# A change to a kernel

A Trainium2 kernel in raw Bass. Each change is traced through the code before it is run; then its result is given, and at the end why.

## The inputs

From the reference program:

~~~python
kernel_name = 'mk_flamingo_gated_d1_seqx_r8_8b3bd0'
~~~

The reference program's inputs, by name, type and shape:

~~~text
x: float32 [2, 256, 256]
ctx_512: float32 [2, 512, 64]
g_xattn: float32 [1]
g_ffn: float32 [1]
L0_xattn_Wq: float32 [256, 256]
L0_xattn_Wkv_expand: float32 [512, 64]
L0_xattn_Wout: float32 [256, 256]
L0_ffn_router_weight: float32 [64, 256]
L0_ffn_gate_up_proj: float32 [64, 256, 192]
L0_ffn_down_proj: float32 [64, 96, 256]
~~~

## The kernel

This version passes the check below. Parts that the changes do not touch are left out, as marked.

~~~python
from contextlib import ExitStack
import concourse.bass as bass
from concourse import mybir
ALU = mybir.AluOpType
ACT = mybir.ActivationFunctionType
AX = mybir.AxisListType
F32 = mybir.dt.float32
BF16 = mybir.dt.bfloat16
F32R = mybir.dt.float32r
U32 = mybir.dt.uint32
P = 128
B, S, H = 2, 256, 256
NH, HD, L = 16, 16, 64
E, I, TOPK, CAP = 64, 96, 8, 128
TILES = B * S // P
QT = S // P
KC = H // P
HP = 32
GROUPS = NH * HD // P
RESERVED = 32
HEADS = B * NH
EPS = 1e-5
BIG = 1e30
WORK = 4352
IDS = 5
XE_RING = Y_RING = 4
XE_SEMS = 8
XE_FIRST = 12
EARLY = 46
NO_TOKEN = TILES * P
NO_ROW = EARLY * CAP
CHUNK = 4
SCORES = 4
ROWS = TILES * TOPK
FIRST_SLOTS = 4
def slots_until(s):
    if s < -1:
        return FIRST_SLOTS
    return min(E, FIRST_SLOTS + 2 + s + (s + 1) // 3)
def slots_of(s):
    return range(slots_until(s - 1), slots_until(s))
def flamingo_moe(nc, x, ctx_kv, g_xattn, g_ffn, wq, wkv, wout, router, gate_up, down, out):
    with ExitStack() as stack:
        def sb(name, shape, dt=F32):
            return stack.enter_context(nc.sbuf_tensor(name, shape, dt))
        def sem(name):
            return stack.enter_context(nc.semaphore(name))
        bank = [stack.enter_context(nc.psum_tensor(f"bank{i}", [P, 512], F32)) for i in range(8)]
        xn2_dram = nc.dram_tensor("xn2_dram", (TILES * P + 1, H), F32, kind="Internal").ap()
        ye_dram = nc.dram_tensor("ye_dram", (EARLY * CAP + 1, H), F32, kind="Internal").ap()
        gate_w = sb("gate_w", [P, E, KC * 2 * I])
        down_w = sb("down_w", [I, E, H])
        x_sb = sb("x_sb", [P, TILES, H])
        xn = sb("xn", [P, TILES, H])
        ident = sb("ident", [P, P])
        mask = sb("mask", [P, 3 * P])
        slot1 = sb("slot1", [P, P], BF16)
        earlier = sb("earlier", [P, P], BF16)
        ones = sb("ones", [P, P], BF16)
        tokens = sb("tokens", [P, TILES * P])
# ... lines 61 to 72 left out
        place1 = sb("place1", [P, TILES, E])
        slot_token = sb("slot_token", [P, E], U32)
        slot_weight = sb("slot_weight", [P, E])
        row8 = sb("row8", [P, ROWS], U32)
        router_sb = sb("router_sb", [E, H])
        rT = sb("rT", [P, KC, E])
        expert_far = sb("expert_far", [P, EARLY])
        xe = sb("xe", [P, XE_RING, H])
        scatter = sb("scatter", [P, TILES * P], F32R)
        y_high = sb("y_high", [P, H], F32R)
        y_low = sb("y_low", [P, H], F32R)
        zero_row = sb("zero_row", [1, H])
        work = sb("work", [P, WORK])
        def carver(tensor, words):
            used = [0]
            def take(n, dt=F32, parts=P):
                a = tensor[0:parts, used[0]:used[0] + n]
                used[0] += n
                assert used[0] <= words
                return a if dt == F32 else a.bitcast(dt)
            return take
        take = carver(gate_w[:, RESERVED:E, :].rearrange("p e n -> p (e n)"), (E - RESERVED) * KC * 2 * I)
        qT = take(GROUPS * B * S).rearrange("p (g t) -> p g t", g=GROUPS)
        kT = take(NH * B * S).rearrange("p (h t) -> p h t", h=NH)
        v_sb = take(TILES * NH * HP).rearrange("p (t h w) -> p t h w", t=TILES, w=HP)
        xnT = take(KC * B * S).rearrange("p (k t) -> p k t", k=KC)
        take = carver(xe[:].rearrange("p r n -> p (r n)"), XE_RING * H)
        wqT = take(KC * H).rearrange("p (k n) -> p k n", k=KC)
        ctxT = take(B * S, parts=L)
        take = carver(work, WORK)
        wq_sb = take(KC * H).rearrange("p (o i) -> p o i", o=KC)
        wkv_sb = take(4 * L).rearrange("p (r l) -> p r l", r=4)
        ctx_sb = take(TILES * L).rearrange("p (t l) -> p t l", t=TILES)
        wout_sb = take(KC * H).rearrange("p (o i) -> p o i", o=KC)
        wout_pad = take(KC * NH * HP).rearrange("p (o h d) -> p o h d", o=KC, d=HP)
        wkT = take(H, parts=L)
        wvT = take(H, parts=L)
        take(H)
        woT = take(4 * H).rearrange("p (g n) -> p g n", g=4)
        take = carver(work, WORK)
        take(4 * S)
        score = [take(3 * P) for _ in range(SCORES)]
        probT = [take(3 * P) for _ in range(2)]
        take = carver(work, WORK)
        attT = take(4 * S).rearrange("p (g t) -> p g t", g=4)
        xn2T = [take(KC * P).rearrange("p (k t) -> p k t", k=KC) for _ in range(2)]
        take = carver(work, WORK)
        onehot = [take(TILES * P // 2, BF16).rearrange("p (t s) -> p t s", t=TILES) for _ in range(2)]
# ... lines 121 to 124 left out
        hT = [take(P, parts=I) for _ in range(2)]
# ... lines 126 to 135 left out
        take = carver(work, WORK)
        take(TILES * P)
        out_t = take(KC * TILES * P).rearrange("p (k t) -> p k t", k=KC)
        used_gates = gate_w[:].rearrange("p e n -> p (e n)")
        def used_up(word):
            return (word - 1) // (KC * 2 * I) + 1
        def xe_of(e):
            if e < XE_FIRST:
                slot = e % XE_SEMS
                return (xe[:, slot, :] if slot < XE_RING else xn[:, slot - XE_RING, :]), 0
            at = (e - XE_FIRST) * H
            return used_gates[:, at:at + H], used_up(at + H)
        def c_of(n):
            at = (E - XE_FIRST + n) * H
            return used_gates[:, at:at + H], used_up(at + H)
        x_in, wq_in, ctx_in, wkv_in, wout_in, router_in, gates_in = (
            sem(n) for n in ("x_in", "wq_in", "ctx_in", "wkv_in", "wout_in", "router_in", "gates_in"))
        gate_w_in, gate_w_late_in, down_w_in = sem("gate_w_in"), sem("gate_w_late_in"), sem("down_w_in")
        ident_built, eps_built, v_padded, consts = sem("ident_built"), sem("eps_built"), sem("v_padded"), sem("consts")
# ... lines 155 to 164 left out
        probT_act, probT_dve, pv_done = (sem(n) for n in ("probT_act", "probT_dve", "pv_done"))
        attT_done, projected, x1_done = (sem(n) for n in ("attT_done", "projected", "x1_done"))
# ... lines 167 to 170 left out
        onehot_done, slots_mm, slots_done, rows_ready = (
            sem(n) for n in ("onehot_done", "slots_mm", "slots_done", "rows_ready"))
        xe_in = [sem(f"xe_in{i}") for i in range(XE_SEMS)]
        xe_turned, xeT_done, gu_mm, silu_done, hid_done, hid_turned, hT_done, y_mm, y_done = (
            sem(n) for n in ("xe_turned", "xeT_done", "gu_mm", "silu_done", "hid_done", "hid_turned",
                             "hT_done", "y_mm", "y_done"))
        y_out = [sem(f"y_out{i}") for i in range(Y_RING)]
        y_high_done, y_low_done, scatter_done, scattered = (
            sem(n) for n in ("y_high_done", "y_low_done", "scatter_done", "scattered"))
        zero_built, zero_stored = sem("zero_built"), sem("zero_stored")
        out_t0_done, out_t1_done, out_turned = sem("out_t0_done"), sem("out_t1_done"), sem("out_turned")
        c_in = [sem(f"c_in{i}") for i in range(TILES)]
        added, out_done, stored = sem("added"), sem("out_done"), sem("stored")
        dve_step = sem("dve_step")
        n_consts = [0]
        x_tiles = x.rearrange("b (t p) h -> p (b t) h", p=P)
        out_tiles = out.rearrange("b (t p) h -> p (b t) h", p=P)
        block = stack.enter_context(nc.Block())
        @block.sync
        def _(sp):
            sp.dma_start(x_sb[:], x_tiles).then_inc(x_in, 16)
            sp.dma_start(wkv_sb, wkv.rearrange("(r p) l -> p r l", p=P)).then_inc(wkv_in, 16)
            for b in range(B):
                sp.dma_start(ctx_sb[:, QT * b:QT * b + QT, :],
                             ctx_kv[b, 0:S, :].rearrange("(t p) l -> p t l", p=P)).then_inc(ctx_in, 16)
            sp.dma_start(wq_sb, wq.rearrange("(o p) i -> p o i", p=P)).then_inc(wq_in, 16)
            sp.dma_start(gates[:, 0:1], g_xattn.partition_broadcast(P)).then_inc(gates_in, 16)
            sp.dma_start(gates[:, 1:2], g_ffn.partition_broadcast(P)).then_inc(gates_in, 16)
            sp.dma_start(wout_sb[:], wout.rearrange("(o p) i -> p o i", p=P)).then_inc(wout_in, 16)
            sp.dma_start(router_sb[:], router).then_inc(router_in, 16)
            def load_gate(e, signal):
                sp.dma_start(gate_w[:, e:e + CHUNK, :],
                             gate_up[e:e + CHUNK].rearrange("e (p c) f -> p e (c f)", c=KC)).then_inc(signal, 16)
            for e in range(0, E, CHUNK):
                if e < RESERVED:
                    load_gate(e, gate_w_in)
                sp.dma_start(down_w[:, e:e + CHUNK, :],
                             down[e:e + CHUNK].rearrange("e i h -> i e h")).then_inc(down_w_in, 16)
            sp.wait_ge(zero_built, 1)
            sp.dma_start(xn2_dram[NO_TOKEN:NO_TOKEN + 1, :], zero_row[:]).then_inc(zero_stored, 16)
            sp.dma_start(ye_dram[NO_ROW:NO_ROW + 1, :], zero_row[:]).then_inc(zero_stored, 16)
            sp.wait_ge(pv_done, HEADS)
            for t in range(TILES):
                sp.wait_ge(xn2_done, t + 1)
                sp.dma_start(xn2_dram[t * P:t * P + P, :], xn[:, t, :]).then_inc(xn2_stored, 16)
            late = RESERVED
            for e in range(EARLY):
                sp.wait_ge(y_done, e + 1)
                sp.dma_start(ye_dram[e * CAP:e * CAP + CAP, :], y_sb[e % Y_RING]).then_inc(y_out[e % Y_RING], 16)
                if e % 2 == 0 and late < E:
                    load_gate(late, gate_w_late_in)
# ... lines 222 to 228 left out
        def _(pool):
            def const(ins):
                n_consts[0] += 1
                ins.then_inc(consts, 1)
# ... lines 233 to 259 left out
            def count_up(out, pattern, base, per_partition):
                const(pool.iota(out, pattern=pattern, base=base, channel_multiplier=per_partition,
                                allow_small_or_imprecise_dtypes=True))
            count_up(slot1[:], [[1, P]], 1, 0)
            count_up(ids[:, :, :, 0], [[0, TILES], [0, E]], 0, 1)
            count_up(ids[:, :, :, 1], [[P, TILES], [0, E]], -NO_TOKEN, 0)
            count_up(tokens[:], [[1, TILES * P]], 0, 0)
            count_up(expert_far[:], [[-CAP, EARLY]], NO_ROW, 0)
            pool.memset(zero_row[:], 0.0).then_inc(zero_built, 1)
            for n in range(HEADS):
                pool.wait_ge(inverted, n + 1)
                for qt, cols in enumerate((slice(0, P), slice(P, 3 * P))):
                    part = score[n % SCORES][:, cols]
                    pool.tensor_scalar(part, part, rrec[:, n, qt:qt + 1], 1.0, ALU.mult, ALU.mult).then_inc(scaled, 1)
            pool.wait_ge(zero_stored, 32)
            pool.wait_ge(xn2_stored, 16 * TILES)
            last_token, last_row = pool.to_reg(NO_TOKEN), pool.to_reg(NO_ROW)
            for e in range(E):
                rows, free_after = xe_of(e)
                pool.wait_ge(slots_done, e + 1)
                if e >= XE_SEMS:
                    pool.wait_ge(xe_in[e % XE_SEMS], 16 * (e // XE_SEMS))
                if XE_SEMS <= e < XE_FIRST:
                    pool.wait_ge(xe_turned, e - XE_SEMS + 1)
                if free_after:
                    pool.wait_ge(gu_mm, free_after)
                pool.indirect_dma_start(
                    out=rows, out_offset=None, in_=xn2_dram,
                    in_offset=bass.IndirectOffsetOnAxis(ap=slot_token[:, e:e + 1], axis=0),
                    bounds_check=last_token, oob_is_err=False).then_inc(xe_in[e % XE_SEMS], 16)
            for r in range(Y_RING):
                pool.wait_ge(y_out[r], 16 * len(range(r, EARLY, Y_RING)))
            pool.wait_ge(rows_ready, 1)
            for c in range(ROWS):
                t, k = c % TILES, c // TILES
                rows, free_after = c_of(c)
                pool.wait_ge(gu_mm, free_after)
                if k:
                    pool.wait_ge(c_in[t], 16 * k)
                pool.indirect_dma_start(
                    out=rows, out_offset=None, in_=ye_dram,
                    in_offset=bass.IndirectOffsetOnAxis(ap=row8[:, t * TOPK + k:t * TOPK + k + 1], axis=0),
                    bounds_check=last_row, oob_is_err=False).then_inc(c_in[t], 16)
        @block.tensor
        def _(pe):
            def turn_blocks(pairs, signal):
                for src, d in pairs:
                    k, m = src.shape
                    last = nc.tensor.transpose(d, src, ident[0:k, 0:k])
                last.then_inc(signal, 1)
            pe.wait_ge(ident_built, 2)
            pe.wait_ge(wkv_in, 16)
# ... lines 312 to 350 left out
            def scores(n):
                b, h = n // NH, n % NH
                g, j = h // (NH // GROUPS), n % 4
                if n >= 4:
                    pe.wait_ge(masked, 2 * (n - 3))
                nc.tensor.matmul(bank[j][:, 0:P], qT[:, g, b * S:b * S + P], kT[:, h, b * S:b * S + P],
                                 start=True, stop=True)
                nc.tensor.matmul(bank[j][:, P:3 * P], qT[:, g, b * S + P:b * S + S], kT[:, h, b * S:b * S + S],
                                 start=True, stop=True).then_inc(scored, 1)
            def turn_probs(n):
                pe.wait_ge(scaled, 2 * n + 2)
                if n >= 2:
                    pe.wait_ge(probT_act if n % 2 == 0 else probT_dve, (n - 2) // 2 + 1)
                for c in range(3):
                    last = nc.tensor.transpose(bank[4 + n % 2][:, c * P:c * P + P],
                                               score[n % SCORES][:, c * P:c * P + P], ident[:])
                last.then_inc(probs_turned, 1)
            def turn_of(group):
                return group + (group > QT * 2)
            def values(n):
                b, h = n // NH, n % NH
                group, j = n // 4, n % 4
                pe.wait_ge(probT_act if n % 2 == 0 else probT_dve, n // 2 + 1)
                if j == 0:
                    turn = turn_of(group)
                    if turn == 7:
                        pe.wait_ge(x1_done, QT)
                    elif turn >= 2:
                        pe.wait_ge(attT_done, group - 1 if turn < 6 else group)
                o = bank[6 + turn_of(group) % 2]
                rows = slice(HP * j, HP * j + HP)
                pt = probT[n % 2]
                nc.tensor.matmul(o[rows, 0:S], v_sb[:, QT * b, h, :], pt[:, 0:2 * P], start=True, stop=False,
                                 skip_group_check=True)
                nc.tensor.matmul(o[rows, P:S], v_sb[:, QT * b + 1, h, :], pt[:, 2 * P:3 * P], start=False,
                                 stop=True, skip_group_check=True).then_inc(pv_done, 1)
            def project(b):
                pe.wait_ge(attT_done, 4 * (b + 1))
                for qt in range(QT):
                    for g in range(4):
                        last = nc.tensor.matmul(bank[7][:, qt * H:qt * H + H], attT[:, g, qt * P:qt * P + P],
                                                woT[:, g, :], start=(g == 0), stop=(g == 3))
                last.then_inc(projected, 1)
            for i in range(HEADS + 4):
                if i < HEADS:
                    scores(i)
                if 0 <= i - 3 < HEADS:
                    turn_probs(i - 3)
                if i >= 4:
                    values(i - 4)
                if i - 4 == NH + 1:
                    project(0)
            project(1)
            pe.wait_ge(consts, n_consts[0])
            pe.wait_ge(masked, 2 * HEADS)
            for t in range(TILES):
# ... lines 407 to 423 left out
            def find_slots(e):
                pe.wait_ge(onehot_done, e + 1)
                if e:
                    pe.wait_ge(slots_done, e)
                for t in range(TILES):
                    last = nc.tensor.matmul(bank[0][:, 0:IDS], onehot[e % 2][:, t, :], ids[:, t, e, :],
                                            start=(t == 0), stop=(t == TILES - 1))
                last.then_inc(slots_mm, 1)
            def turn_rows(e):
                pe.wait_ge(xe_in[e % XE_SEMS], 16 * (e // XE_SEMS) + 16)
                if e:
                    pe.wait_ge(xeT_done, e)
                rows = xe_of(e)[0].rearrange("s (p c) -> s c p", c=KC)
                for c in range(KC):
                    last = nc.tensor.transpose(bank[1][:, c * P:c * P + P], rows[:, c, :], ident[:])
                last.then_inc(xe_turned, 1)
            def gate_up_of(e):
                if e == RESERVED:
                    pe.wait_ge(gate_w_late_in, 16 * ((E - RESERVED) // CHUNK))
                pe.wait_ge(xeT_done, e + 1)
                if e >= 2:
                    pe.wait_ge(hid_done, e - 1)
                for c in range(KC):
                    last = nc.tensor.matmul(bank[3 + e % 2][:, 0:2 * I], xeT[e % 2][:, c, :],
                                            gate_w[:, e, c * 2 * I:(c + 1) * 2 * I], start=(c == 0), stop=(c == KC - 1))
                last.then_inc(gu_mm, 1)
            def scatter_late(e):
                pe.wait_ge(scatter_done, e - EARLY + 1)
                pe.wait_ge(y_high_done, e - EARLY + 1)
                pe.wait_ge(y_low_done, e - EARLY + 1)
                if e == EARLY:
                    pe.wait_ge(rows_ready, 1)
                for k in range(KC):
                    for part in (y_high, y_low):
                        last = nc.tensor.matmul(bank[6 + k][:], part[:, k * P:k * P + P], scatter[:],
                                                start=(e == EARLY and part is y_high),
                                                stop=(e == E - 1 and part is y_low))
                last.then_inc(scattered, 1)
            def down_of(e):
                pe.wait_ge(hT_done, e + 1)
                if e > EARLY:
                    pe.wait_ge(y_high_done, e - EARLY)
                    pe.wait_ge(y_low_done, e - EARLY)
                elif e:
                    pe.wait_ge(y_done, e)
                nc.tensor.matmul(bank[2][:, 0:H], hT[e % 2], down_w[:, e, :], start=True, stop=True).then_inc(y_mm, 1)
            def turn_hidden(e):
                pe.wait_ge(hid_done, e + 1)
                if e:
                    pe.wait_ge(hT_done, e)
                nc.tensor.transpose(bank[5][0:I, 0:P], hid[e % 2], ident[:]).then_inc(hid_turned, 1)
            for e in range(FIRST_SLOTS):
                find_slots(e)
            for s in range(-1, E + 3):
                found = list(slots_of(s))
                if found:
                    find_slots(found[0])
# ... lines 481 to 483 left out
                    gate_up_of(s)
                if found[1:]:
                    find_slots(found[1])
                if EARLY <= s - 3:
                    scatter_late(s - 3)
                if 0 <= s - 2 < E:
                    down_of(s - 2)
                if 0 <= s - 1 < E:
# ... lines 492 to 500 left out
        def _(act):
# ... lines 502 to 526 left out
            for i in range(HEADS + 5):
# ... lines 528 to 533 left out
                n = i - 3
                if 0 <= n < HEADS and n % 2 == 0:
                    act.wait_ge(probs_turned, n + 1)
                    if n >= 2:
                        act.wait_ge(pv_done, n - 1)
                    copy(probT[0], bank[4][:, 0:3 * P]).then_inc(probT_act, 1)
                if i >= 8 and i % 4 == 0:
                    group = i // 4 - 2
                    act.wait_ge(pv_done, 4 * group + 4)
                    if group >= 4:
                        act.wait_ge(projected, 1)
                    turn = group + (group > QT * 2)
                    copy(attT[:, group % 4, :], bank[6 + turn % 2][:, 0:S]).then_inc(attT_done, 1)
            act.wait_ge(var_done, 2)
            nc.scalar.activation(std[:], mv[:, :, 1], ACT.Sqrt, bias=eps[:]).then_inc(std_done, 1)
# ... lines 549 to 555 left out
            for s in range(-1, E + 3):
                if s + 1 < E:
                    e = s + 1
                    act.wait_ge(xe_turned, e + 1)
                    if e >= 2:
                        act.wait_ge(gu_mm, e - 1)
                    copy(xeT[e % 2].rearrange("p k t -> p (k t)"), bank[1][:, 0:KC * P]).then_inc(xeT_done, 1)
                if 0 <= s < E:
                    e = s
                    act.wait_ge(gu_mm, e + 1)
                    if e >= 2:
                        act.wait_ge(hid_done, e - 1)
                    nc.scalar.activation(sil[e % 2], bank[3 + e % 2][:, 0:I], ACT.Silu).then_inc(silu_done, 1)
                if 0 <= s - 2 < E:
                    e = s - 2
                    act.wait_ge(y_mm, e + 1)
                    if e >= EARLY:
                        if e > EARLY:
                            act.wait_ge(scattered, e - EARLY)
                        nc.scalar.activation(y_high[:], bank[2][:, 0:H], ACT.Copy,
                                             scale=slot_weight[:, e:e + 1]).then_inc(y_high_done, 1)
                    else:
                        if e >= Y_RING:
                            act.wait_ge(y_out[e % Y_RING], 16 * (e // Y_RING))
                        nc.scalar.activation(y_sb[e % Y_RING], bank[2][:, 0:H], ACT.Copy,
                                             scale=slot_weight[:, e:e + 1]).then_inc(y_done, 1)
                if 0 <= s - 1 < E:
                    e = s - 1
                    act.wait_ge(hid_turned, e + 1)
                    if e >= 2:
                        act.wait_ge(y_mm, e - 1)
                    copy(hT[e % 2], bank[5][0:I, 0:P]).then_inc(hT_done, 1)
            for r in range(Y_RING):
                act.wait_ge(y_out[r], 16 * len(range(r, EARLY, Y_RING)))
            act.wait_ge(scattered, E - EARLY)
            for half in range(2):
                cols = slice(half * 2 * P, half * 2 * P + 2 * P)
                copy(out_t[:, 0, cols], bank[6][:, cols]).then_inc(out_t0_done, 1)
        @block.vector
        def _(dve):
            v = nc.vector
            steps = [0]
            def then(ins):
                steps[0] += 1
                ins.then_inc(dve_step, 1)
                dve.wait_ge(dve_step, steps[0])
# ... lines 602 to 629 left out
            def mask_scores(n):
                dve.wait_ge(scored, n + 1)
                if n >= SCORES:
                    dve.wait_ge(probs_turned, n - SCORES + 1)
                for qt, cols in enumerate((slice(0, P), slice(P, 3 * P))):
                    v.tensor_tensor_reduce(score[n % SCORES][:, cols], bank[n % 4][:, cols], mask[:, cols], 1.0, BIG,
                                           ALU.add, ALU.min, rmin[:, n, qt:qt + 1]).then_inc(masked, 1)
            def residual(b):
                dve.wait_ge(projected, b + 1)
                for qt in range(QT):
                    t = QT * b + qt
                    v.scalar_tensor_tensor(out=x_sb[:, t, :], in0=bank[7][:, qt * H:qt * H + H],
                                           scalar=tgates[:, 0:1], in1=x_sb[:, t, :],
                                           op0=ALU.mult, op1=ALU.add).then_inc(x1_done, 1)
                for qt in range(QT):
                    t = QT * b + qt
                    dve.wait_ge(x1_done, t + 1)
                    last = v.bn_stats(stats[:, t, :], x_sb[:, t, :])
                then(last)
                for qt in range(QT):
                    t = QT * b + qt
                    last = v.bn_aggr(mv[:, t, :], stats[:, t, :])
                if b == B - 1:
                    last.then_inc(var_done, 1)
            dve.wait_ge(tanh_done, 1)
            dve.wait_ge(consts, n_consts[0])
            for i in range(HEADS + 3):
                if i < HEADS:
# ... lines 658 to 662 left out
                n = i - 3
                if 0 <= n < HEADS and n % 2 == 1:
                    dve.wait_ge(probs_turned, n + 1)
                    if n >= 2:
                        dve.wait_ge(pv_done, n - 1)
                    v.tensor_copy(probT[1], bank[5][:, 0:3 * P]).then_inc(probT_dve, 1)
                if i == NH + 6:
                    residual(0)
            residual(1)
            dve.wait_ge(std_done, 2)
            then(v.reciprocal(rstd[:], std[:]))
            for t in range(TILES):
                v.tensor_scalar(xn[:, t, :], x_sb[:, t, :], mv[:, t, 0:1], rstd[:, t:t + 1],
                                ALU.subtract, ALU.mult).then_inc(xn2_done, 1)
            def over_experts(a):
                return a.unsqueeze(2).broadcast_to([P, TILES, E])
# ... lines 679 to 704 left out
            def find_rows():
# ... lines 706 to 714 left out
                then(last)
                v.tensor_scalar(row8[:], far8.rearrange("p t k -> p (t k)"), -1.0, float(NO_ROW),
                                ALU.mult, ALU.add).then_inc(rows_ready, 1)
            def add_rows(c):
                t, k = c % TILES, c // TILES
                dve.wait_ge(c_in[t], 16 * k + 16)
                if k:
                    dve.wait_ge(added, c - (TILES - 1))
                v.tensor_tensor(x_sb[:, t, :], x_sb[:, t, :], c_of(c)[0], ALU.add).then_inc(added, 1)
            def mark_slots(e):
                if e >= 2:
                    dve.wait_ge(slots_mm, e - 1)
                v.tensor_tensor(onehot[e % 2], slot1[:].unsqueeze(1).broadcast_to([P, TILES, P]),
                                place1[:, :, e:e + 1].broadcast_to([P, TILES, P]),
                                ALU.is_equal).then_inc(onehot_done, 1)
            def read_slots(e):
                dve.wait_ge(slots_mm, e + 1)
                v.tensor_scalar(slot_token[:, e:e + 1], bank[0][:, 0:1], float(NO_TOKEN),
                                bank[0][:, 1:2], ALU.add, ALU.add)
                v.tensor_reduce(slot_weight[:, e:e + 1], bank[0][:, 2:IDS], AX.X, ALU.add).then_inc(slots_done, 1)
            rows_added = 0
            for e in range(FIRST_SLOTS):
                mark_slots(e)
                if e:
# ... lines 739 to 742 left out
            for s in range(-1, E + 3):
# ... lines 744 to 750 left out
                if 0 <= s < E:
                    e = s
                    dve.wait_ge(silu_done, e + 1)
                    if e >= 2:
                        dve.wait_ge(hid_turned, e - 1)
                    v.tensor_tensor(hid[e % 2], sil[e % 2], bank[3 + e % 2][:, I:2 * I], ALU.mult).then_inc(hid_done, 1)
                if found[1:]:
                    read_slots(found[1])
                if ahead[1:]:
                    mark_slots(ahead[1])
                if EARLY <= s - 2 < E:
                    e = s - 2
                    if e > EARLY:
                        dve.wait_ge(scattered, e - EARLY)
                    v.tensor_scalar(scatter[:], tokens[:], slot_token[:, e:e + 1], None,
                                    ALU.is_equal).then_inc(scatter_done, 1)
                    dve.wait_ge(y_high_done, e - EARLY + 1)
                    v.scalar_tensor_tensor(out=y_low[:], in0=bank[2][:, 0:H], scalar=slot_weight[:, e:e + 1],
                                           in1=y_high[:].bitcast(F32), op0=ALU.mult,
                                           op1=ALU.subtract).then_inc(y_low_done, 1)
                due = 2 * (s - EARLY - 4) if s >= EARLY + 4 else 0
                while rows_added < min(due, ROWS):
                    add_rows(rows_added)
                    rows_added += 1
            while rows_added < ROWS:
                add_rows(rows_added)
                rows_added += 1
            for r in range(Y_RING):
                dve.wait_ge(y_out[r], 16 * len(range(r, EARLY, Y_RING)))
            dve.wait_ge(scattered, E - EARLY)
            for half in range(2):
                cols = slice(half * 2 * P, half * 2 * P + 2 * P)
                v.tensor_copy(out_t[:, 1, cols], bank[7][:, cols]).then_inc(out_t1_done, 1)
            for t in range(TILES):
                dve.wait_ge(out_turned, t + 1)
                dve.wait_ge(added, ROWS)
                v.tensor_tensor(xn[:, t, :], bank[(0, 1, 3, 4)[t]][:, 0:H], x_sb[:, t, :],
                                ALU.add).then_inc(out_done, 1)
_INS = ['x', 'ctx_512', 'g_xattn', 'g_ffn', 'L0_xattn_Wq', 'L0_xattn_Wkv_expand', 'L0_xattn_Wout',
        'L0_ffn_router_weight', 'L0_ffn_gate_up_proj', 'L0_ffn_down_proj']
_OUTS = [((B, S, H), 'float32')]
def kernel(**inputs):
# ... lines 793 to 798 left out
    for name in _INS:
        a = _np.ascontiguousarray(inputs[name])
        arrays[f"in_{name}_dram"] = a
        args.append(nc.dram_tensor(f"in_{name}_dram", a.shape, _mybir.dt.from_np(a.dtype), kind="ExternalInput").ap())
    for i, (shape, dtype) in enumerate(_OUTS):
        dt = _mybir.dt.from_np(_np.dtype(dtype))
        args.append(nc.dram_tensor(f"out_{i}_dram", shape, dt, kind="ExternalOutput").ap())
# ... lines 806 to 810 left out
~~~

## The check

Each version is built for the chip and then run in the instruction-level simulator with its race detector on. The run must end, and the outputs must be finite and agree with the reference within bounds. A version can fail by a data race, a semaphore race, a deadlock, NaN or inf, wrong values, a read of memory that it has not written, or a refusal by the build. The simulator fills memory that was never written with NaN and refuses most reads of bytes that still belong to an earlier tile.

## Change 1, to the kernel above

~~~diff
--- before.py
+++ after.py
@@ -31,8 +31,12 @@
 NO_ROW = EARLY * CAP
 CHUNK = 4
 SCORES = 4
+PROBS = 8
 ROWS = TILES * TOPK
+BLOCKS = TOPK + 1
 FIRST_SLOTS = 4
+ADD_STEPS = (56, 57, 60, 61)
+X_STEPS = (42, 48, 54, 60)
 def slots_until(s):
     if s < -1:
         return FIRST_SLOTS
@@ -49,7 +53,7 @@
         xn2_dram = nc.dram_tensor("xn2_dram", (TILES * P + 1, H), F32, kind="Internal").ap()
         ye_dram = nc.dram_tensor("ye_dram", (EARLY * CAP + 1, H), F32, kind="Internal").ap()
         gate_w = sb("gate_w", [P, E, KC * 2 * I])
-        down_w = sb("down_w", [I, E, H])
+        down_all = sb("down_all", [P, E, H])
         x_sb = sb("x_sb", [P, TILES, H])
         xn = sb("xn", [P, TILES, H])
         ident = sb("ident", [P, P])
@@ -74,14 +78,12 @@
         slot_token = sb("slot_token", [P, E], U32)
         slot_weight = sb("slot_weight", [P, E])
         row8 = sb("row8", [P, ROWS], U32)
-        router_sb = sb("router_sb", [E, H])
         rT = sb("rT", [P, KC, E])
         expert_far = sb("expert_far", [P, EARLY])
         xe = sb("xe", [P, XE_RING, H])
-        scatter = sb("scatter", [P, TILES * P], F32R)
-        y_high = sb("y_high", [P, H], F32R)
-        y_low = sb("y_low", [P, H], F32R)
-        zero_row = sb("zero_row", [1, H])
+        scatter = [sb(f"scatter{b}", [P, TILES * P], F32R) for b in range(2)]
+        y_high = [sb(f"y_high{b}", [P, H], F32R) for b in range(2)]
+        y_low = [sb(f"y_low{b}", [P, H], F32R) for b in range(2)]
         work = sb("work", [P, WORK])
         def carver(tensor, words):
             used = [0]
@@ -91,6 +93,7 @@
                 assert used[0] <= words
                 return a if dt == F32 else a.bitcast(dt)
             return take
+        down_w, zero_row = down_all[0:I], down_all[I:I + 1, 0, :]
         take = carver(gate_w[:, RESERVED:E, :].rearrange("p e n -> p (e n)"), (E - RESERVED) * KC * 2 * I)
         qT = take(GROUPS * B * S).rearrange("p (g t) -> p g t", g=GROUPS)
         kT = take(NH * B * S).rearrange("p (h t) -> p h t", h=NH)
@@ -99,6 +102,10 @@
         take = carver(xe[:].rearrange("p r n -> p (r n)"), XE_RING * H)
         wqT = take(KC * H).rearrange("p (k n) -> p k n", k=KC)
         ctxT = take(B * S, parts=L)
+        take = carver(xe[:].rearrange("p r n -> p (r n)"), XE_RING * H)
+        probT = [take(3 * P) for _ in range(2)]
+        probT += [xnT.rearrange("p k t -> p (k t)")[:, b * 3 * P:(b + 1) * 3 * P] for b in range(2)]
+        probT += [xn[:].rearrange("p t h -> p (t h)")[:, b * 3 * P:(b + 1) * 3 * P] for b in range(2)]
         take = carver(work, WORK)
         wq_sb = take(KC * H).rearrange("p (o i) -> p o i", o=KC)
         wkv_sb = take(4 * L).rearrange("p (r l) -> p r l", r=4)
@@ -107,12 +114,12 @@
         wout_pad = take(KC * NH * HP).rearrange("p (o h d) -> p o h d", o=KC, d=HP)
         wkT = take(H, parts=L)
         wvT = take(H, parts=L)
-        take(H)
+        router_sb = take(H, parts=E)
         woT = take(4 * H).rearrange("p (g n) -> p g n", g=4)
         take = carver(work, WORK)
         take(4 * S)
         score = [take(3 * P) for _ in range(SCORES)]
-        probT = [take(3 * P) for _ in range(2)]
+        probT += [take(3 * P) for _ in range(2)]
         take = carver(work, WORK)
         attT = take(4 * S).rearrange("p (g t) -> p g t", g=4)
         xn2T = [take(KC * P).rearrange("p (k t) -> p k t", k=KC) for _ in range(2)]
@@ -145,9 +152,11 @@
                 return (xe[:, slot, :] if slot < XE_RING else xn[:, slot - XE_RING, :]), 0
             at = (e - XE_FIRST) * H
             return used_gates[:, at:at + H], used_up(at + H)
-        def c_of(n):
-            at = (E - XE_FIRST + n) * H
-            return used_gates[:, at:at + H], used_up(at + H)
+        def blocks_of(t, first, count):
+            at = (E - XE_FIRST + t * BLOCKS + first) * H
+            return used_gates[:, at:at + count * H], used_up(at + count * H)
+        def y_bank(e):
+            return bank[0 if e > EARLY and (e - EARLY) % 2 else 2]
         x_in, wq_in, ctx_in, wkv_in, wout_in, router_in, gates_in = (
             sem(n) for n in ("x_in", "wq_in", "ctx_in", "wkv_in", "wout_in", "router_in", "gates_in"))
         gate_w_in, gate_w_late_in, down_w_in = sem("gate_w_in"), sem("gate_w_late_in"), sem("down_w_in")
@@ -180,6 +189,7 @@
         zero_built, zero_stored = sem("zero_built"), sem("zero_stored")
         out_t0_done, out_t1_done, out_turned = sem("out_t0_done"), sem("out_t1_done"), sem("out_turned")
         c_in = [sem(f"c_in{i}") for i in range(TILES)]
+        x_copied = sem("x_copied")
         added, out_done, stored = sem("added"), sem("out_done"), sem("stored")
         dve_step = sem("dve_step")
         n_consts = [0]
@@ -197,18 +207,18 @@
             sp.dma_start(gates[:, 0:1], g_xattn.partition_broadcast(P)).then_inc(gates_in, 16)
             sp.dma_start(gates[:, 1:2], g_ffn.partition_broadcast(P)).then_inc(gates_in, 16)
             sp.dma_start(wout_sb[:], wout.rearrange("(o p) i -> p o i", p=P)).then_inc(wout_in, 16)
-            sp.dma_start(router_sb[:], router).then_inc(router_in, 16)
+            sp.dma_start(router_sb, router).then_inc(router_in, 16)
             def load_gate(e, signal):
-                sp.dma_start(gate_w[:, e:e + CHUNK, :],
-                             gate_up[e:e + CHUNK].rearrange("e (p c) f -> p e (c f)", c=KC)).then_inc(signal, 16)
+                sp.dma_start(gate_w[:, e:e + CHUNK, :].rearrange("p e (c f) -> p e c f", c=KC),
+                             gate_up[e:e + CHUNK].rearrange("e (c p) f -> p e c f", c=KC)).then_inc(signal, 16)
             for e in range(0, E, CHUNK):
                 if e < RESERVED:
                     load_gate(e, gate_w_in)
                 sp.dma_start(down_w[:, e:e + CHUNK, :],
                              down[e:e + CHUNK].rearrange("e i h -> i e h")).then_inc(down_w_in, 16)
             sp.wait_ge(zero_built, 1)
-            sp.dma_start(xn2_dram[NO_TOKEN:NO_TOKEN + 1, :], zero_row[:]).then_inc(zero_stored, 16)
-            sp.dma_start(ye_dram[NO_ROW:NO_ROW + 1, :], zero_row[:]).then_inc(zero_stored, 16)
+            sp.dma_start(xn2_dram[NO_TOKEN:NO_TOKEN + 1, :], zero_row).then_inc(zero_stored, 16)
+            sp.dma_start(ye_dram[NO_ROW:NO_ROW + 1, :], zero_row).then_inc(zero_stored, 16)
             sp.wait_ge(pv_done, HEADS)
             for t in range(TILES):
                 sp.wait_ge(xn2_done, t + 1)
@@ -265,7 +275,9 @@
             count_up(ids[:, :, :, 1], [[P, TILES], [0, E]], -NO_TOKEN, 0)
             count_up(tokens[:], [[1, TILES * P]], 0, 0)
             count_up(expert_far[:], [[-CAP, EARLY]], NO_ROW, 0)
-            pool.memset(zero_row[:], 0.0).then_inc(zero_built, 1)
+            pool.wait_ge(consts, n_consts[0])
+            pool.memset(zero_row, 0.0).then_inc(zero_built, 1)
+            pool.wait_ge(zero_built, 1)
             for n in range(HEADS):
                 pool.wait_ge(inverted, n + 1)
                 for qt, cols in enumerate((slice(0, P), slice(P, 3 * P))):
@@ -291,11 +303,9 @@
                 pool.wait_ge(y_out[r], 16 * len(range(r, EARLY, Y_RING)))
             pool.wait_ge(rows_ready, 1)
             for c in range(ROWS):
-                t, k = c % TILES, c // TILES
-                rows, free_after = c_of(c)
+                t, k = c // TOPK, c % TOPK
+                rows, free_after = blocks_of(t, k, 1)
                 pool.wait_ge(gu_mm, free_after)
-                if k:
-                    pool.wait_ge(c_in[t], 16 * k)
                 pool.indirect_dma_start(
                     out=rows, out_offset=None, in_=ye_dram,
                     in_offset=bass.IndirectOffsetOnAxis(ap=row8[:, t * TOPK + k:t * TOPK + k + 1], axis=0),
@@ -367,23 +377,23 @@
                 last.then_inc(probs_turned, 1)
             def turn_of(group):
                 return group + (group > QT * 2)
-            def values(n):
-                b, h = n // NH, n % NH
-                group, j = n // 4, n % 4
-                pe.wait_ge(probT_act if n % 2 == 0 else probT_dve, n // 2 + 1)
-                if j == 0:
-                    turn = turn_of(group)
-                    if turn == 7:
-                        pe.wait_ge(x1_done, QT)
-                    elif turn >= 2:
-                        pe.wait_ge(attT_done, group - 1 if turn < 6 else group)
-                o = bank[6 + turn_of(group) % 2]
-                rows = slice(HP * j, HP * j + HP)
-                pt = probT[n % 2]
-                nc.tensor.matmul(o[rows, 0:S], v_sb[:, QT * b, h, :], pt[:, 0:2 * P], start=True, stop=False,
-                                 skip_group_check=True)
-                nc.tensor.matmul(o[rows, P:S], v_sb[:, QT * b + 1, h, :], pt[:, 2 * P:3 * P], start=False,
-                                 stop=True, skip_group_check=True).then_inc(pv_done, 1)
+            def values(group):
+                b, turn = group // 4, turn_of(group)
+                pe.wait_ge(probT_act, 2 * group + 2)
+                pe.wait_ge(probT_dve, 2 * group + 2)
+                if turn == 7:
+                    pe.wait_ge(x1_done, QT)
+                elif turn >= 2:
+                    pe.wait_ge(attT_done, group - 1 if turn < 6 else group)
+                o = bank[6 + turn % 2]
+                for j in range(4):
+                    nc.tensor.matmul(o[HP * j:HP * j + HP, 0:S], v_sb[:, QT * b, (4 * group + j) % NH, :],
+                                     probT[(4 * group + j) % PROBS][:, 0:2 * P], start=True, stop=False,
+                                     skip_group_check=True)
+                for j in range(4):
+                    nc.tensor.matmul(o[HP * j:HP * j + HP, P:S], v_sb[:, QT * b + 1, (4 * group + j) % NH, :],
+                                     probT[(4 * group + j) % PROBS][:, 2 * P:3 * P], start=False, stop=True,
+                                     skip_group_check=True).then_inc(pv_done, 1)
             def project(b):
                 pe.wait_ge(attT_done, 4 * (b + 1))
                 for qt in range(QT):
@@ -396,8 +406,8 @@
                     scores(i)
                 if 0 <= i - 3 < HEADS:
                     turn_probs(i - 3)
-                if i >= 4:
-                    values(i - 4)
+                if i >= 4 and i % 4 == 3:
+                    values(i // 4 - 1)
                 if i - 4 == NH + 1:
                     project(0)
             project(1)
@@ -433,7 +443,7 @@
                 pe.wait_ge(xe_in[e % XE_SEMS], 16 * (e // XE_SEMS) + 16)
                 if e:
                     pe.wait_ge(xeT_done, e)
-                rows = xe_of(e)[0].rearrange("s (p c) -> s c p", c=KC)
+                rows = xe_of(e)[0].rearrange("s (c p) -> s c p", c=KC)
                 for c in range(KC):
                     last = nc.tensor.transpose(bank[1][:, c * P:c * P + P], rows[:, c, :], ident[:])
                 last.then_inc(xe_turned, 1)
@@ -448,25 +458,28 @@
                                             gate_w[:, e, c * 2 * I:(c + 1) * 2 * I], start=(c == 0), stop=(c == KC - 1))
                 last.then_inc(gu_mm, 1)
             def scatter_late(e):
-                pe.wait_ge(scatter_done, e - EARLY + 1)
-                pe.wait_ge(y_high_done, e - EARLY + 1)
-                pe.wait_ge(y_low_done, e - EARLY + 1)
-                if e == EARLY:
+                n = e - EARLY
+                pe.wait_ge(scatter_done, n + 1)
+                pe.wait_ge(y_high_done, n + 1)
+                pe.wait_ge(y_low_done, n + 1)
+                if n == 0:
                     pe.wait_ge(rows_ready, 1)
                 for k in range(KC):
-                    for part in (y_high, y_low):
-                        last = nc.tensor.matmul(bank[6 + k][:], part[:, k * P:k * P + P], scatter[:],
-                                                start=(e == EARLY and part is y_high),
-                                                stop=(e == E - 1 and part is y_low))
+                    for part in (0, 1):
+                        last = nc.tensor.matmul(bank[6 + k][:], (y_high, y_low)[part][n % 2][:, k * P:k * P + P],
+                                                scatter[n % 2][:], start=(n == 0 and part == 0),
+                                                stop=(e == E - 1 and part == 1))
                 last.then_inc(scattered, 1)
             def down_of(e):
                 pe.wait_ge(hT_done, e + 1)
-                if e > EARLY:
-                    pe.wait_ge(y_high_done, e - EARLY)
-                    pe.wait_ge(y_low_done, e - EARLY)
+                if e >= EARLY + 2:
+                    pe.wait_ge(y_high_done, e - EARLY - 1)
+                    pe.wait_ge(y_low_done, e - EARLY - 1)
+                elif e == EARLY + 1:
+                    pe.wait_ge(slots_done, E)
                 elif e:
                     pe.wait_ge(y_done, e)
-                nc.tensor.matmul(bank[2][:, 0:H], hT[e % 2], down_w[:, e, :], start=True, stop=True).then_inc(y_mm, 1)
+                nc.tensor.matmul(y_bank(e)[:, 0:H], hT[e % 2], down_w[:, e, :], start=True, stop=True).then_inc(y_mm, 1)
             def turn_hidden(e):
                 pe.wait_ge(hid_done, e + 1)
                 if e:
@@ -474,7 +487,7 @@
                 nc.tensor.transpose(bank[5][0:I, 0:P], hid[e % 2], ident[:]).then_inc(hid_turned, 1)
             for e in range(FIRST_SLOTS):
                 find_slots(e)
-            for s in range(-1, E + 3):
+            for s in range(-1, E + 4):
                 found = list(slots_of(s))
                 if found:
                     find_slots(found[0])
@@ -484,8 +497,8 @@
                     gate_up_of(s)
                 if found[1:]:
                     find_slots(found[1])
-                if EARLY <= s - 3:
-                    scatter_late(s - 3)
+                if EARLY <= s - 4:
+                    scatter_late(s - 4)
                 if 0 <= s - 2 < E:
                     down_of(s - 2)
                 if 0 <= s - 1 < E:
@@ -534,9 +547,9 @@
                 n = i - 3
                 if 0 <= n < HEADS and n % 2 == 0:
                     act.wait_ge(probs_turned, n + 1)
-                    if n >= 2:
-                        act.wait_ge(pv_done, n - 1)
-                    copy(probT[0], bank[4][:, 0:3 * P]).then_inc(probT_act, 1)
+                    if n >= PROBS:
+                        act.wait_ge(pv_done, 4 * ((n - PROBS) // 4) + 4)
+                    copy(probT[n % PROBS], bank[4][:, 0:3 * P]).then_inc(probT_act, 1)
                 if i >= 8 and i % 4 == 0:
                     group = i // 4 - 2
                     act.wait_ge(pv_done, 4 * group + 4)
@@ -570,9 +583,9 @@
                     e = s - 2
                     act.wait_ge(y_mm, e + 1)
                     if e >= EARLY:
-                        if e > EARLY:
-                            act.wait_ge(scattered, e - EARLY)
-                        nc.scalar.activation(y_high[:], bank[2][:, 0:H], ACT.Copy,
+                        if e >= EARLY + 2:
+                            act.wait_ge(scattered, e - EARLY - 1)
+                        nc.scalar.activation(y_high[(e - EARLY) % 2][:], y_bank(e)[:, 0:H], ACT.Copy,
                                              scale=slot_weight[:, e:e + 1]).then_inc(y_high_done, 1)
                     else:
                         if e >= Y_RING:
@@ -585,6 +598,11 @@
                     if e >= 2:
                         act.wait_ge(y_mm, e - 1)
                     copy(hT[e % 2], bank[5][0:I, 0:P]).then_inc(hT_done, 1)
+                if s in X_STEPS:
+                    t = X_STEPS.index(s)
+                    block, free_after = blocks_of(t, TOPK, 1)
+                    act.wait_ge(gu_mm, free_after)
+                    copy(block, x_sb[:, t, :]).then_inc(x_copied, 1)
             for r in range(Y_RING):
                 act.wait_ge(y_out[r], 16 * len(range(r, EARLY, Y_RING)))
             act.wait_ge(scattered, E - EARLY)
@@ -663,9 +681,9 @@
                 n = i - 3
                 if 0 <= n < HEADS and n % 2 == 1:
                     dve.wait_ge(probs_turned, n + 1)
-                    if n >= 2:
-                        dve.wait_ge(pv_done, n - 1)
-                    v.tensor_copy(probT[1], bank[5][:, 0:3 * P]).then_inc(probT_dve, 1)
+                    if n >= PROBS:
+                        dve.wait_ge(pv_done, 4 * ((n - PROBS) // 4) + 4)
+                    v.tensor_copy(probT[n % PROBS], bank[5][:, 0:3 * P]).then_inc(probT_dve, 1)
                 if i == NH + 6:
                     residual(0)
             residual(1)
@@ -715,24 +733,24 @@
                 then(last)
                 v.tensor_scalar(row8[:], far8.rearrange("p t k -> p (t k)"), -1.0, float(NO_ROW),
                                 ALU.mult, ALU.add).then_inc(rows_ready, 1)
-            def add_rows(c):
-                t, k = c % TILES, c // TILES
-                dve.wait_ge(c_in[t], 16 * k + 16)
-                if k:
-                    dve.wait_ge(added, c - (TILES - 1))
-                v.tensor_tensor(x_sb[:, t, :], x_sb[:, t, :], c_of(c)[0], ALU.add).then_inc(added, 1)
+            def add_rows(t, half):
+                if half == 0:
+                    dve.wait_ge(c_in[t], 16 * TOPK)
+                    dve.wait_ge(x_copied, t + 1)
+                cols = slice(half * P, half * P + P)
+                rows = blocks_of(t, 0, BLOCKS)[0].rearrange("p (k h) -> p h k", k=BLOCKS)
+                v.tensor_reduce(x_sb[:, t, cols], rows[:, cols, :], AX.X, ALU.add).then_inc(added, 1)
             def mark_slots(e):
                 if e >= 2:
                     dve.wait_ge(slots_mm, e - 1)
-                v.tensor_tensor(onehot[e % 2], slot1[:].unsqueeze(1).broadcast_to([P, TILES, P]),
-                                place1[:, :, e:e + 1].broadcast_to([P, TILES, P]),
-                                ALU.is_equal).then_inc(onehot_done, 1)
+                for t in range(TILES):
+                    last = v.tensor_scalar(onehot[e % 2][:, t, :], slot1[:], place1[:, t, e:e + 1], None, ALU.is_equal)
+                last.then_inc(onehot_done, 1)
             def read_slots(e):
                 dve.wait_ge(slots_mm, e + 1)
                 v.tensor_scalar(slot_token[:, e:e + 1], bank[0][:, 0:1], float(NO_TOKEN),
                                 bank[0][:, 1:2], ALU.add, ALU.add)
                 v.tensor_reduce(slot_weight[:, e:e + 1], bank[0][:, 2:IDS], AX.X, ALU.add).then_inc(slots_done, 1)
-            rows_added = 0
             for e in range(FIRST_SLOTS):
                 mark_slots(e)
                 if e:
@@ -760,21 +778,21 @@
                     mark_slots(ahead[1])
                 if EARLY <= s - 2 < E:
                     e = s - 2
-                    if e > EARLY:
-                        dve.wait_ge(scattered, e - EARLY)
-                    v.tensor_scalar(scatter[:], tokens[:], slot_token[:, e:e + 1], None,
+                    n = e - EARLY
+                    if n >= 2:
+                        dve.wait_ge(scattered, n - 1)
+                    v.tensor_scalar(scatter[n % 2][:], tokens[:], slot_token[:, e:e + 1], None,
                                     ALU.is_equal).then_inc(scatter_done, 1)
-                    dve.wait_ge(y_high_done, e - EARLY + 1)
-                    v.scalar_tensor_tensor(out=y_low[:], in0=bank[2][:, 0:H], scalar=slot_weight[:, e:e + 1],
-                                           in1=y_high[:].bitcast(F32), op0=ALU.mult,
+                    dve.wait_ge(y_high_done, n + 1)
+                    v.scalar_tensor_tensor(out=y_low[n % 2][:], in0=y_bank(e)[:, 0:H], scalar=slot_weight[:, e:e + 1],
+                                           in1=y_high[n % 2][:].bitcast(F32), op0=ALU.mult,
                                            op1=ALU.subtract).then_inc(y_low_done, 1)
-                due = 2 * (s - EARLY - 4) if s >= EARLY + 4 else 0
-                while rows_added < min(due, ROWS):
-                    add_rows(rows_added)
-                    rows_added += 1
-            while rows_added < ROWS:
-                add_rows(rows_added)
-                rows_added += 1
+                if s in ADD_STEPS:
+                    at = ADD_STEPS.index(s)
+                    add_rows(at // 2, at % 2)
+            for t in range(len(ADD_STEPS) // 2, TILES):
+                for half in range(2):
+                    add_rows(t, half)
             for r in range(Y_RING):
                 dve.wait_ge(y_out[r], 16 * len(range(r, EARLY, Y_RING)))
             dve.wait_ge(scattered, E - EARLY)
@@ -783,7 +801,7 @@
                 v.tensor_copy(out_t[:, 1, cols], bank[7][:, cols]).then_inc(out_t1_done, 1)
             for t in range(TILES):
                 dve.wait_ge(out_turned, t + 1)
-                dve.wait_ge(added, ROWS)
+                dve.wait_ge(added, 2 * (t + 1))
                 v.tensor_tensor(xn[:, t, :], bank[(0, 1, 3, 4)[t]][:, 0:H], x_sb[:, t, :],
                                 ALU.add).then_inc(out_done, 1)
 _INS = ['x', 'ctx_512', 'g_xattn', 'g_ffn', 'L0_xattn_Wq', 'L0_xattn_Wkv_expand', 'L0_xattn_Wout',
~~~

### Trace

1. Hunks in diff order.
 - Constants PROBS=8, BLOCKS=9, ADD_STEPS, X_STEPS.
 - `down_w` becomes partitions 0..95 of `down_all`; `zero_row` is partition 96, expert 0.
 - `router_sb` moves into `work`; `scatter`, `y_high`, `y_low` become pairs.
 - `probT` becomes eight buffers: two in `xe`, two over `xnT`, two in `xn`, two in `work`.
 - `c_of` becomes `blocks_of`; `y_bank` alternates banks 2 and 0; new semaphore `x_copied`.
 - `load_gate` and `turn_rows` change from (p c) to (c p).
 - Pool: waits around the zero memset; the gather loop is tile-major, without its `c_in` waits.
 - PE: `values` per group of four heads; `scatter_late` one step later; new `down_of` waits.
 - ACT and DVE: ring waits, x copied to a ninth block, `add_rows` as a reduction, `mark_slots` as four instructions.

2. Space. The names printed add up, in bytes per partition: `gate_w` 98304, `down_all` 65536, `x_sb`, `xn` and `xe` 12288, `ident` 512, `mask` 1536, three bf16 squares 768, `tokens` 2048, `place1` 1024, slot arrays 512, `row8` 128, `rT` 512, `expert_far` 184, `scatter` pair 4096, y pairs 4096, `work` 17408. That is 208952. `ids`, if bf16, adds 4*64*5*2=2560, giving 211512 against about 208 KiB (224 KiB less the 16 KiB descriptor scratch in the Trainium skill's SBUF page). Lines 61 to 72 hide the remaining small tensors, with about 1,300 left for them. The change adds 4096 and frees 2048 (`router_sb`, `zero_row`). The total cannot be formed exactly; statistics such as `rmin` and `rrec` take 256 each. This stays an open risk.

3. `zero_row`. Does a down load overwrite it? `down_w = down_all[0:I]` ends at partition 95, while the memset touches 96, a quadrant start. SP waits `zero_built` 1 before both stores. The added `pool.wait_ge(consts, n_consts[0])` counts only earlier Pool constants, so it can be met.

4. Gate layout. `gate_w[p, e, c*192+f]` now holds `gate_up[e, c*128+p, f]`. `turn_rows` takes columns c*128+p for chunk c, and `gate_up_of` multiplies chunk c by weights `c*2*I:(c+1)*2*I`. Both sides changed together. In the source the e stride 49152 is twice the c stride 24576, and the last run is contiguous.

5. `probT` storage. `work` offsets: `wq_sb` 0, `wkv_sb` 512, `ctx_sb` 768, `wout_sb` 1024, `wout_pad` 1536, `wkT` 2560, `wvT` 2816, `router_sb` 3072, `woT` 3328..4352. The two `work` buffers sit at 2560..3328, over `wkT`, `wvT` and now `router_sb`. Is `router_sb` turned before head 7 writes `probT[7]` (2944..3328)? Its reader is in left-out lines, either 312-350 (before the loop) or 407-423 (after it), so the printed code does not settle it. `wqT`, `ctxT`, `xnT` and `xn` are projection inputs, and the printed loop contains only scores, turns, values and project. A first `probT` copy waits `probs_turned`, which follows every earlier PE read; the Trainium skill's TensorE page has matmuls complete in program order.
 Later writers: DVE writes `xn` after `projected`, hence after all value reads. Late gates over `xnT` start after `y_done` 1. Both are ordered.

6. `probT` ring. Even heads use ACT slots 0,2,4,6 and odd ones DVE slots 1,3,5,7. n=8..11 waits `pv_done` 4 (group 0, slots 0..3); n=12..15 waits 8; n=31 waits 4*(23//4)+4=24 (group 5, slots 4..7). Exactly the last users.

7. Can the group order deadlock? `values(0)` runs at PE i=7; head 3 was turned at i=6 and copied by DVE at i=6. `values(3)` is at i=19, ACT copies group 3 at i=20, `project(0)` is at i=21, DVE `residual(0)` at i=22. Group 6 (turn 7) at i=31 waits `x1_done` 2. Group 7 at i=35 waits `attT_done` 7, supplied by ACT i=32. The old `values(7)` also ran at i=11, after `turn_probs(8)`, so ACT's i=12 wait keeps its place. No cycle.

8. PSUM bits in `values`. Four start matmuls run in different quadrants, then four accumulate on columns P:S. The PSUM page clears bits per bank and quadrant, so quadrant 1's start leaves quadrant 0's bits alone. Bank 6 for group 4 waits `attT_done` 3, after group 2 was read; group 5 (turn 6) waits 5. Closed.

9. `y_bank`: e=46 uses bank 2, 47 bank 0, 48 bank 2, 63 bank 0. Does `find_slots` still use bank 0? `slots_until(43)`=63 and `slots_until(44)`=64, so the last search is at s=44; `down_of(47)` at s=49 waits `slots_done` 64, after DVE's last read. e=48 waits `y_high_done` 1 and `y_low_done` 1, the readers of 46; e=46 waits `y_done` 46. The final use of bank 0 by the turned output depends on `out_t`, made after `scattered` 18, which needed every `y_low`.

10. Late pairs. For n=2, ACT and DVE wait `scattered` 1, so pair 0 has been read. PE issues `scatter_late(e)` at s=e+4; the producers at step e+2 need only `scattered` of e-2, issued at PE step e+2 before `down_of(e)`. The last, 63, falls at s=67, inside `range(-1, E + 4)`. Start is only at n=0, part 0; stop at 63, part 1.

11. Blocks. Tile t starts at word (52+9t)*256, just above the last `xe_of` at 52*256. Tile 0 block 0 ends at 13568, `used_up` 36. Tile 1 block 7 ends at 17664, wait 46. Tile 3 block 8 ends at 22528 of 24576, wait 59. These waits exceed 32, so the late gate loads have landed. ACT copies x at s=42,48,54,60 with needs 41,47,53,59, all under the s+1 it already awaited.

12. Removed Pool `c_in` waits. Eight gathers each add 16; the only wait is `16 * TOPK` = 128, the full total, so no partial count can deceive it. The destinations are distinct blocks. More gathers may be outstanding; the Trainium skill warns that too many Pool descriptors can hang but gives no count that decides this.

13. `add_rows`. It reads [P,128,9] with k innermost and reduces X. The ninth block is x, so the sum includes the residual. Writing `x_sb` waits `x_copied` t+1. At s=56 it needs `x_copied` 1 (ACT s=42), and at s=60 `x_copied` 2. Pool reaches those gathers after `y_out` for 46 experts and `rows_ready`, none dependent on DVE step 56. The final wait `2 * (t + 1)` matches two increments per tile, in order.

14. `mark_slots` writes four [P,128] slices with a [P,1] scalar `place1[:, t, e:e+1]`, the same comparison. One increment on the last covers an in-order DVE queue. The ring wait on `slots_mm` stays ahead of all four.

15. Weighing. No printed line gives a race, cycle or wrong index. The riskiest new access is `probT[7]` over `router_sb`, which the printed lines leave open; for the other setup operands, `act.wait_ge(probs_turned, n + 1)` and its DVE twin order the copies after the PE's setup reads. Next is the tight SBUF total. The forecast is a pass.

Verdict before the run: it passes the check (chance of passing: 86 in 100).

### Result

The version passed the check. It also gave the right result on a Trainium2 chip.

## Why change 1 passed

A near version failed with a data race:

~~~text
RaceCondition: Serialization hazard (Pool instruction with Q7 core 6 writing SBUF partitions 96-111 then Pool instruction with Q7 core 0 writing SBUF partitions 96-111): the earlier instruction is Pool instruction #25 and engine Pool is only synchronized with Pool instructions through #17 when the current instruction issues; two Q7 cores both reading, or both writing, the same 16 SBUF partitions at the same time can corrupt data and hang the Pool engine (seen on trn2 hardware). Make the Pool engine wait for the earlier instruction's completion before it issues the current one.
Earlier instruction:
[cut]
~~~

From that version to this one:

~~~diff
--- before.py
+++ after.py
@@ -276,5 +276,7 @@
             count_up(tokens[:], [[1, TILES * P]], 0, 0)
             count_up(expert_far[:], [[-CAP, EARLY]], NO_ROW, 0)
+            pool.wait_ge(consts, n_consts[0])
             pool.memset(zero_row, 0.0).then_inc(zero_built, 1)
+            pool.wait_ge(zero_built, 1)
             for n in range(HEADS):
                 pool.wait_ge(inverted, n + 1)
~~~

The easiest place to break is the memset of `zero_row`, now `down_all[I:I + 1, 0, :]` at partition 96. Q7 cores are counted from the operand's start partition, so core 0 writes it. The constants before it start at partition 0, so core 6 writes partitions 96-111. The near version lacks both Pool waits, and its message names that pair: core 6 writing in Pool instruction #25 (likely the `expert_far` iota), then core 0. Pool was synchronized only through #17. The bytes differ, but the rule, which the message states, forbids two cores both writing the same 16 partitions at once. The Trainium skill's GPSIMD page gives the basis: consecutive Pool instructions are no barrier between cores.

`pool.wait_ge(consts, n_consts[0])` makes the engine wait for the earlier constants before the memset. `pool.wait_ge(zero_built, 1)` covers the reverse pair, core 0's memset and core 6's share of the first `tensor_scalar` on `score`. `pool.wait_ge(inverted, n + 1)` does not wait for the memset. A version with only one of the two waits was not run. In the earlier passing kernel `zero_row` was its own `[1, H]` tensor from partition 0, so core 0 served partitions 0-15 in every one of these instructions.

The trace in hindsight. The forecast was right. The deciding place was step 3, which saw partition 96 and tested whether SP waits for the memset, whether down loads overlap it and whether the `consts` wait can be met. It never asked what that wait prevents, left `pool.wait_ge(zero_built, 1)` unexamined and missed the Q7-core hazard. Step 15 ranked `probT[7]` over `router_sb` as riskiest instead. Left-out lines carried step 2 (SBUF total) and step 5 (when `router_sb` is turned); the pass settles both, since the kernel built and no race or wrong value appeared. Step 12's doubt about outstanding Pool descriptors is settled for this run by the correct result on the chip.

To carry over. When a Pool operand moves to a start partition other than 0, work out which Q7 core serves each 16-partition group in it and in the Pool instructions before and after it. Where two cores meet on a group, both reading or both writing, look for a Pool wait on the earlier instruction's completion or an explicit drain, even if the bytes differ.
